# A change to a kernel

A Trainium2 kernel in raw Bass. Each change is traced through the code before it is run; then its result is given, and at the end why.

## The inputs

The reference program's inputs, by name, type and shape:

~~~text
x: float32 [3125, 128]
src: int32 [53125]
dst: int32 [53125]
L0_gnn_W: float32 [128, 128]
L0_gnn_b: float32 [128]
L0_gnn_gamma: float32 [128]
L0_gnn_beta: float32 [128]
L1_gnn_gcn_w: float32 [128, 128]
L1_gnn_gcn_b: float32 [128]
L1_gnn_gat_w: float32 [128, 256]
L1_gnn_att_src: float32 [2, 128]
L1_gnn_att_dst: float32 [2, 128]
L1_gnn_gat_b: float32 [128]
L1_gnn_ln_gamma: float32 [128]
L1_gnn_ln_beta: float32 [128]
L2_gnn_W: float32 [5, 256, 256]
L2_gnn_w_ih: float32 [768, 256]
L2_gnn_w_hh: float32 [768, 256]
L2_gnn_b_ih: float32 [768]
L2_gnn_b_hh: float32 [768]
L2_gnn_l0_w: float32 [256, 384]
L2_gnn_l0_b: float32 [256]
L2_gnn_l1_w: float32 [128, 256]
L2_gnn_l1_b: float32 [128]
L3_gnn_W_map: float32 [128, 128]
L3_gnn_b_map: float32 [128]
L3_gnn_W1: float32 [128, 64]
L3_gnn_att_src1: float32 [8, 8]
L3_gnn_att_dst1: float32 [8, 8]
L3_gnn_b1: float32 [64]
L3_gnn_W2: float32 [64, 128]
L3_gnn_att_src2: float32 [1, 128]
L3_gnn_att_dst2: float32 [1, 128]
L3_gnn_b2: float32 [128]
~~~

## The kernel

This version passes the check below. Parts that the changes do not touch are left out, as marked.

~~~python
from contextlib import ExitStack
import numpy as np
import concourse.bass as bass
from concourse import mybir
F32 = mybir.dt.float32
BF16 = mybir.dt.bfloat16
I32 = mybir.dt.int32
F16 = mybir.dt.float16
F32R = mybir.dt.float32r
ALU = mybir.AluOpType
ACT = mybir.ActivationFunctionType
AX = mybir.AxisListType
P = 128
# ... lines 14 to 16 left out
NT = -(-N // P)
# ... lines 18 to 24 left out
REAL = ET + NT - 1
KJ = 7
KP = 64
STEPS = KP * KJ
HEADS = 8
ROWS = 64 + HEADS
SUMS = ROWS + HEADS + 1
EG = 4
# ... lines 33 to 44 stand in the diff
EPS = 1e-5
S2 = 256
LAYERS = 5
W = 16
NW = 196
ND = NW * W
ROW = NT * W
# ... lines 52 to 57 left out
HRING = 8
# ... lines 59 to 71 left out
NGC = 8
GCN_TILES = (2, 3, 3, 3, 3, 3, 4, 4)
# ... lines 74 to 86 left out
class Chain:
    def __init__(self, nc, name):
        self.nc, self.name = nc, name
        self.done = nc.alloc_semaphore(name + "_done")
        self.landed = nc.alloc_semaphore(name + "_landed")
        self.fetched = nc.alloc_semaphore(name + "_fetched")
# ... lines 93 to 154 left out
def grid(ap, at, rows, width, pitch=EPR):
# ... lines 156 to 162 left out
class EdgeTables:
    def __init__(self, k, st, ps):
        nc = k.nc
        self.k, self.ps = k, ps
        sb = lambda name, shape, dt=F32: k.sb("tables_" + name, shape, dt, st)
# ... lines 168 to 184 left out
        self.add_f, self.over = sb("add_f", [1, STEPS]), sb("over", [1, 4, STEPS])
        self.tail = sb("tail", [P, 1])
        (self.drawn, self.loaded, self.made, self.stored, self.counted, self.fetched, self.kept, self.turned, self.taken,
         self.placed, self.ended) = (
            nc.alloc_semaphore("tables_" + n) for n in (
# ... lines 190 to 219 left out
    def vector_rows(self, e):
        k, ps, made = self.k, self.ps, self.made
# ... lines 222 to 243 left out
        e.tensor_scalar(self.tile_i[0:KP, :], ps[0:KP, 7, 480:480 + KJ], -1.0, None, ALU.add).then_inc(made, 1)
        e.tensor_scalar(self.tile_c[:], ps[0:KP, 7, 480:480 + KJ], -1.0, None, ALU.add)
        e.scalar_tensor_tensor(self.win_r[:], ps[0:1, 7, 0:STEPS], -1.0, self.step_row[0:1, :], ALU.mult, ALU.add).then_inc(made, 1)
        e.wait_ge(made, 8)
        e.tensor_tensor(self.win_c[:], self.step_c[:], self.tile_c[:], ALU.subtract)
        e.tensor_scalar(self.add_f[:], self.win_r[:], float(SUMS), float(SUMS), ALU.mult, ALU.add)
        e.tensor_scalar(k.tab_r[:], self.win_r[:], 3.0 * HEADS, 3.0 * HEADS, ALU.mult, ALU.add).then_inc(made, 1)
        e.wait_ge(made, 9)
        e.tensor_scalar(self.win128[:], self.win_c[:], float(P), None, ALU.mult).then_inc(made, 1)
        for b in range(4):
            inst = e.tensor_scalar(self.over[:, b, :], self.win_r[:], 6.0 * (b + 1) - 1.0, 512.0 - 6 * SUMS, ALU.is_ge, ALU.mult)
        inst.then_inc(self.placed, 1)
# ... lines 256 to 264 stand in the diff
        part = lambda n: self.rows[0:KP, :, n * P:(n + 1) * P]
        e.wait_ge(made, 10)
        e.wait_ge(self.fetched, 16 * KJ)
        for j in range(KJ):
            inst = e.tensor_scalar(self.place_r[:, j, :], self.rows[0:KP, j, P:2 * P], self.win128[:, j:j + 1], None, ALU.subtract)
        e.tensor_scalar(self.sf[:], part(0), -float(NSRC), None, ALU.add)
        e.tensor_tensor(self.bf[:], part(1), self.win128[:].unsqueeze(2).to_broadcast([KP, KJ, P]), ALU.subtract).then_inc(made, 1)
# ... lines 272 to 277 left out
        e.tensor_tensor(self.last_r[:], part(3), self.valid_r[:], ALU.mult).then_inc(made, 1)
        e.wait_ge(made, 14)
        e.tensor_scalar(k.cut[:, 0], self.start_r[:], -BIG, None, ALU.mult)
        e.tensor_scalar(k.cut[:, 1], self.last_r[:], -BIG, None, ALU.mult).then_inc(made, 1)
# ... lines 282 to 285 left out
        e.tensor_copy(self.any8[:], self.any_f[:].unsqueeze(3).to_broadcast([KP, 2, KJ, 8])).then_inc(made, 1)
    def vector_steps(self, e):
        k, ps = self.k, self.ps
# ... lines 289 to 298 left out
        for at in (slice(KP - 1, CHUNK_AT[-2], KP), slice(CHUNK_AT[-1] - 1, CHUNK_AT[-1])):
            e.scalar_tensor_tensor(k.last[:, at], k.valid[:, at], self.tail[:, 0:1], k.last[:, at], ALU.mult, ALU.max)
    def scalar_steps(self, e):
        k, ps = self.k, self.ps
# ... lines 303 to 307 left out
        ps = self.ps
# ... lines 309 to 316 left out
    def tensor_turn(self, e):
        ps, ident = self.ps, self.k.ident
# ... lines 319 to 327 left out
class SpansNorm:
    TILES = 21
    BIAS, STAT, MERGE, SPREAD, ROOT, INVERSE, SCALE = 3, 4, 15, 18, 20, 22, 24
    def __init__(self, k, st, rows):
        self.gamma, self.beta, self.bias = rows
        self.stats, self.both = k.sb("norm_stats", [P, NT, 6], F32, st), k.sb("norm_both", [P, NT, 2], F32, st)
# ... lines 334 to 337 left out
        self.steps, self.eased, self.added = (k.nc.alloc_semaphore("ends_" + n) for n in ("steps", "eased", "added"))
# ... lines 339 to 390 left out
class Kernel:
# ... lines 392 to 395 left out
    def name(self, what):
        self.count += 1
        return f"{what}_{self.count}"
    def sb(self, what, shape, dt=F32, stack=None, side=None):
        return (stack or self.stack).enter_context(self.nc.sbuf_tensor(self.name(what), shape, dt, side=side))
    def far(self, what, shape, dt=F32, stack=None):
        return self.sb(what, shape, dt, stack, "right")
    def dram(self, what, shape, dt=F32):
        return self.nc.dram_tensor(self.name(what), shape, dt, kind="Internal").ap()
    def psum(self, stack, shape=(P, 8, 512)):
        return stack.enter_context(self.nc.psum_tensor(self.name("psum"), list(shape), F32))
    def constants(self):
        sb = self.sb
        self.ident = sb("ident", [P, P])
        self.iota = sb("iota", [P, P])
        self.pidx = sb("pidx", [P, 1])
        self.ones = sb("ones", [P, P])
# ... lines 413 to 417 left out
        self.begun, self.begins = self.nc.alloc_semaphore("begun"), 0
# ... lines 419 to 439 left out
    def edge_places(self):
        self.row_2 = self.far("b2", [P, D])
        self.w_all2 = self.far("w2", [64, D + 2])
        self.w2, self.wa2 = self.w_all2[:, 0:D], self.w_all2[:, D:D + 2].rearrange("p (a h) -> p a h", a=2)
        self.edge_stack = ExitStack()
        far = lambda *a: self.far(*a, stack=self.edge_stack)
        self.edge_table = self.dram("edge_table", [NP, ROWS])
        self.edge_hx, self.edge_ad = far("edge_hx", [P, NT, ROWS]), far("edge_ad", [P, NT, HEADS])
# ... lines 448 to 453 stand in the diff
        self.last = far("last", [P, STEPS])
        self.cut = far("cut", [KP, 2, KJ, P], BF16)
        self.rows_start = far("rows_start", [8, STEPS])
        self.rows_last = far("rows_last", [8, STEPS])
    def adjacency(self, h, own, parts, norms, cols, ident_h, loaded):
        nc = self.nc
        self.adj = self.dram("adj", [P, NW, ROW], F16)
        st = ExitStack()
        keyt, lowt = self.sb("keyt", [P, BP], F32, st), self.sb("lowt", [P, LP], F16, st)
        route_r, until_r = self.sb("route_r", [1, LP], I32, st), self.sb("until_r", [1, NW], I32, st)
        node = self.sb("node", [P, NT], F32, st)
        tile_i, before = self.sb("node_tile", [P, NT], I32, st), self.sb("node_before", [P, NT], F32, st)
# ... lines 466 to 468 left out
        ps = self.psum(st)
# ... lines 470 to 482 left out
    def adjacency_tables(self, ps, keyt, lowt, route_r, until_r, iota_hot, iota_low, nodes, norm, fold, h, norms, first_w):
        nc = self.nc
        st = ExitStack()
        sb = lambda *a: self.sb(*a, stack=st)
# ... lines 487 to 502 left out
        (loaded, stored, fetched, counted, made, turned, taken, walls) = (nc.alloc_semaphore("pairs_" + n) for n in (
            "loaded", "stored", "fetched", "counted", "made", "turned", "taken", "walls"))
        drawn, nodes_in = nc.alloc_semaphore("pairs_drawn"), nc.alloc_semaphore("nodes_in")
        node, node_tile, before, dst_rows = nodes
# ... lines 507 to 512 left out
        stats, both = sb("first_stats", [P, NT, 6]), sb("first_both", [P, NT, 2])
        numbered, spread, compared, tiled, normed, rooted, listed = (nc.alloc_semaphore("nodes_" + n) for n in (
            "numbered", "spread", "compared", "tiled", "normed", "rooted", "listed"))
        flat = ps[:].rearrange("p b n -> p (b n)")
# ... lines 517 to 668 left out
    def adjacency_counts(self, ps, keyt, lowt, route_r, until_r, iota_hot, iota_low, nodes, norm, fold, h, first_w, own,
                         parts, norms, cols, ident_h, loaded):
        nc = self.nc
        st = ExitStack()
        hot = self.sb("count_hot", [P, HRING, ROW], F16, st)
# ... lines 674 to 676 left out
        blank, hots, made, evicted, freed = (nc.alloc_semaphore("counts_" + n) for n in (
# ... lines 678 to 680 left out
        flat = ps[:].rearrange("p b n -> p (b n)")
        node, node_tile, before, dst_rows = nodes
# ... lines 683 to 685 left out
        until, after = self.sb("node_until", [P, NT], F32, st), self.sb("node_after", [P, NT], F32, st)
        step_on = self.sb("node_step_on", [P, 2, P], F32, st)
        deg, root = self.sb("node_degree", [P, NT], F32, st), self.sb("node_root", [P, NT], F32, st)
        brought, under, summed, ended, moved, degree = (nc.alloc_semaphore("degree_" + n) for n in (
# ... lines 690 to 698 left out
        folds, kept = nc.alloc_semaphore("fold_made"), nc.alloc_semaphore("fold_kept")
# ... lines 700 to 709 left out
        with nc.Block() as block:
# ... lines 711 to 738 left out
            def _(e):
                def degrees(at):
# ... lines 741 to 768 left out
                    elif at > 2 * rounds + 6:
                        n, part = divmod(at - 2 * rounds - 7, 3)
# ... lines 771 to 900 left out
    def gcn_spans(self):
        ends = [P * sum(GCN_TILES[:c]) for c in range(NGC + 1)]
        spans = [(lo, min(ND, hi)) for lo, hi in zip(ends, ends[1:])]
        return spans, [[(t, min(P, hi - t * P)) for t in range(lo // P, -(-hi // P))] for lo, hi in spans]
    def gcn_first(self, parts, norms, x1, batch, load, cols, stream, ident_h, loaded, ahead):
        nc = self.nc
        st = ExitStack()
        ps = self.psum(st)
# ... lines 909 to 913 left out
        widened, streamed, taken, own_in, seen, normed, rooted, given, also = (
            nc.alloc_semaphore("first_" + n) for n in (
# ... lines 916 to 1002 left out
    def gcn_second(self, parts, out, ht, rows, weights, cols, stream, loaded, mixed, batch, first_stats, w1, ident_h, spent):
        nc = self.nc
        st = ExitStack()
        bias, gamma, beta = rows
        ps = self.psum(st)
        sums = self.sb("gcn_sums", [P, 2, GC], F32, st)
        stats, both = self.sb("gcn_stats", [P, NT, 6], F32, st), self.sb("gcn_both", [P, NT, 2], F32, st)
        scale, shift = self.sb("gcn_scale", [P, NT], F32, st), self.sb("gcn_shift", [P, NT], F32, st)
        widened, streamed, near, far, summed, turned, own_in, begun, steps, rooted, eased, back, kept = (
            nc.alloc_semaphore("second_" + n) for n in (
                "widened", "streamed", "near", "far", "summed", "turned", "own_in", "begun", "steps", "rooted", "eased", "back", "kept"))
        brought, laid, added, merged, roots, scaled, rows_v, rows_a, faced, featured, produced = (
            nc.alloc_semaphore("entry_" + n) for n in (
# ... lines 1016 to 1295 left out
        (low, _, _), (high, _, _) = self.lanes
        low.run(high, *others)
    def to_features(self, ps, h, ht, width=D):
        flat = ps[:].rearrange("p b n -> p (b n)")
# ... lines 1300 to 1311 left out
    def layer_norm(self, st, x, d, gamma=None, beta=None, taken=None):
        stats = taken if taken is not None else self.sb("stats", [P, NT, 6], F32, st)
        both = self.sb("mean_var", [P, NT, 2], F32, st)
# ... lines 1315 to 1344 left out
    def row(self, name, st, parts=P):
# ... lines 1346 to 1368 left out
    def edge_attend(self, finish, spare_g, spare_t):
        c = self.c
        st = ExitStack()
        table, hx, ad = self.edge_table, self.edge_hx, self.edge_ad
        high = self.sb("edge_high", [P, 2, NT, HEADS], F32, st)
        tab = self.sb("edge_tab", [P, NT, 3, HEADS], BF16, st)
        ps = self.psum(st)
# ... lines 1376 to 1386 left out
    def edge_chunks(self, ps, table, acc, ad, high, tab, spare_g, spare_t):
        nc = self.nc
        st = ExitStack()
        floor, minus, out_r, tab_r = self.floor, self.minus, self.out_r, self.tab_r
        begun = nc.alloc_semaphore("edge_begun")
        end, groups = len(CHUNKS) - 1, REAL // EG
        tiles = KP // SROWS
        free_g = spare_g[:].rearrange("p t w -> p (t w)")
        masked, logit, top = (free_g[:, n * KP * HEADS:(n + 1) * KP * HEADS].rearrange("p (s h) -> p s h", h=HEADS) for n in range(3))
        part = spare_t[:, 0:NT * SUMS].rearrange("p (t w) -> p t w", w=SUMS)
        fwd, bwd = (spare_t[:, NP - (n + 1) * tiles * P:NP - n * tiles * P].rearrange("p (i q) -> p i q", q=P) for n in range(2))
        rows = self.sb("edge_rows", [P, 2, KP, SUMS], F32, st)
        hot = self.sb("edge_hot", [P, KP, P], F32, st)
# ... lines 1400 to 1404 left out
        one = self.sb("edge_one", [P, RING, EG * P], F16, st)
        cut = self.sb("edge_cut", [P, 2, KJ, tiles, P], BF16, st)
        carry = self.sb("edge_carry", [HEADS, 2 * (KP + 2)], F32, st)
        chosen = self.sb("edge_chosen", [P, 2, tiles, SROWS], F32, st)
        carried = self.sb("edge_carried", [P, 2, tiles], F32, st)
        spread_rows = self.sb("edge_spread_rows", [KP, KP, HEADS], BF16, st)
        of_head = self.sb("edge_of_head", [P, HEADS], F32, st)
# ... lines 1412 to 1425 stand in the diff
        src_in = [nc.alloc_semaphore(f"edge_src_in{b}") for b in range(2)]
        flat = ps[:].rearrange("p b n -> p (b n)")
        by_line = ps[:, 5, :].rearrange("p (i q) -> p i q", i=tiles)
# ... lines 1429 to 1438 stand in the diff
        due = [min(groups, 60 + 10 * c) for c in range(end + 1)]
        assert all(EG * due[c] >= first_step[c] + size[c] for c in range(end + 1))
        assert all(-(-n // PART) == KP // PART for n in size)
        share = KP // PART
        share_of = lambda c, q: range(q * PART, min(size[c], (q + 1) * PART))
        half = KP // 2
        side = [c % 2 for c in range(end + 1)]
        row = lambda c: rows[:, side[c], 0:size[c], :]
        arrival = side
        landed = [16 * sum(by_pool[k] for k in range(c + 1) if arrival[k] == arrival[c]) for c in range(end + 1)]
        steps = lambda c: slice(first_step[c], first_step[c] + size[c])
# ... lines 1450 to 1455 left out
        pieces = [(way, i, lo, min(KJ, lo + 4)) for way in range(2) for i in range(tiles) for lo in range(0, KJ, 4)]
        with nc.Block() as block:
# ... lines 1458 to 1487 left out
            def _(e):
# ... lines 1489 to 1498 left out
                def find(share):
                    for m, lo, hi in share:
                        if lo == 0:
                            e.wait_ge(src_in[m % 2], 16 * (m // 2) + 16)
                        for t in range(lo, hi):
                            n = m * NT + t
                            if n >= RING:
                                e.wait_ge(pulled, n - RING + 1)
                            e.tensor_scalar(one[:, n % RING, :], src_wide[:, m % 2, :], self.tile_ids[:, t:t + 1], None,
                                            ALU.is_equal).then_inc(ones, 1)
                def draw(m):
                    c, s = batches[m]
                    e.wait_ge(pulled, (m + 1) * NT)
                    if c >= 2:
                        e.wait_ge(summed, share * (c - 1))
                    for j in range(2):
# ... lines 1515 to 1542 stand in the diff
                e.memset(carry[:], -BIG)
                e.memset(zero[:], 0.0)
                e.tensor_copy(tab[:, :, 0, :], ad[:])
                e.tensor_tensor(high[:, 0], ad[:], acc[:, :, 64:72], ALU.add).then_inc(begun, 1)
                e.wait_ge(split, 2)
                e.tensor_tensor(part[:, :, 0:ROWS], part[:, :, 0:ROWS], parts[:, :, 1, :], ALU.subtract).then_inc(begun, 1)
                e.wait_ge(begun, 2)
                e.memset(acc[:, :, 64:72], 1.0)
                e.scalar_tensor_tensor(high[:, 0], high[:, 0], NEG, high[:, 0], ALU.mult, ALU.max)
                e.tensor_tensor(ad[:], ad[:], tab[:, :, 0, :], ALU.subtract).then_inc(begun, 1)
                e.wait_ge(begun, 4)
                e.tensor_copy(tab[:, :, 1, :], ad[:]).then_inc(begun, 1)
                e.wait_ge(begun, 5)
                e.tensor_tensor(ad[:], ad[:], tab[:, :, 1, :], ALU.subtract).then_inc(begun, 1)
                e.wait_ge(begun, 6)
                e.tensor_copy(tab[:, :, 2, :], ad[:]).then_inc(begun, 1)
# ... lines 1559 to 1564 left out
                for c in range(end + 1):
# ... lines 1566 to 1583 left out
                    if c == 0:
                        e.wait_ge(packed, len(pieces))
                        e.wait_ge(copied, 2)
# ... lines 1587 to 1589 left out
                    for i, m, j, at in lines_of(c):
                        e.tensor_tensor_scan(fwd[0:m, i, :], cut[0:m, 0, j, at, :], by_line[0:m, i, :], -BIG, ALU.add, ALU.max)
                        inst = e.tensor_tensor_scan(bwd[0:m, i, ::-1], cut[0:m, 1, j, at, ::-1], by_line[0:m, i, ::-1], -BIG,
                                                    ALU.add, ALU.max)
                    inst.then_inc(first, 1)
                    e.wait_ge(first, 2 * c + 1)
                    of_steps = of_step[:].unsqueeze(1).to_broadcast([P, tiles, SROWS])
                    if c:
                        e.wait_ge(carried_in, 2 * c)
# ... lines 1599 to 1608 stand in the diff
                    e.wait_ge(carries_up, c + 1)
                    e.tensor_tensor(chosen[:].rearrange("p w i s -> p (w i) s"), back,
                                    of_step[:].unsqueeze(1).to_broadcast([P, 2 * tiles, SROWS]), ALU.mult).then_inc(carried_in, 1)
                    e.wait_ge(carried_in, 2 * c + 1)
                    e.tensor_reduce(carried[:], chosen[:], AX.X, ALU.add).then_inc(carried_in, 1)
                    e.wait_ge(carried_in, 2 * c + 2)
# ... lines 1615 to 1628 left out
                    e.tensor_tensor(top[:, 0:n], peak[:, 0:n], on_dst[:, steps(c), :], ALU.add).then_inc(falls, 1)
                    e.wait_ge(falls, 4 * c + 1)
                    e.scalar_tensor_tensor(top[:, 0:n], top[:, 0:n], NEG, top[:, 0:n], ALU.mult, ALU.max).then_inc(falls, 1)
                    e.wait_ge(falls, 4 * c + 2)
                    e.wait_ge(logits, 3 * c + 3)
                    e.tensor_tensor(logit[:, 0:n], logit[:, 0:n], top[:, 0:n], ALU.subtract).then_inc(falls, 1)
                    e.wait_ge(falls, 4 * c + 3)
# ... lines 1636 to 1672 stand in the diff
                        e.wait_ge(begun, 2 * n - 1)
                    e.copy(parts[:, :, n, :], part[:, :, 0:ROWS] if n else acc[:]).then_inc(split, 1)
                near(0)
                near(1)
                near(2)
                for n, (way, i, lo, hi) in enumerate(pieces):
                    e.wait_ge(spread, n + 1)
                    e.copy(cut[:, way, lo:hi, i, :], ps[:, n % 4, 0:(hi - lo) * P].rearrange("p (j q) -> p j q", q=P)).then_inc(packed, 1)
                for c in range(end + 1):
                    n = size[c]
                    for q in range(share):
                        if c and q == share - 1:
                            take(c - 1)
                        if c:
                            e.wait_ge(summed, share * (c - 1) + q + 1)
                        for s in share_of(c, q):
                            k = first_step[c] + s
                            inst = e.activation(hot[:, s, :], self.iota[:], ACT.Abs, bias=minus[:, k:k + 1])
                        inst.then_inc(hots, 1)
# ... lines 1692 to 1706 stand in the diff
                def pack(n):
                    way, i, lo, hi = pieces[n]
                    if n >= 4:
                        e.wait_ge(packed, n - 3)
                    e.matmul(ps[:, n % 4, 0:(hi - lo) * P], spread_rows[:, i * SROWS:(i + 1) * SROWS, :].rearrange("p s h -> p (s h)"),
                             self.cut[:, way, lo:hi, :].rearrange("p j q -> p (j q)"), start=True, stop=True).then_inc(spread, 1)
                def offsets(g, n, turn):
                    regs = tab_regs[2 * EG * turn:2 * EG * turn + n * EG]
                    e.load(regs, tab_r[0:1, g * EG:(g + n) * EG])
                    return [e.snap(r, min_val=0, max_val=3 * HEADS * (NT - 1)) for r in regs]
# ... lines 1717 to 1724 left out
                def pull(share):
                    for m, lo, hi in share:
                        if lo == 0:
                            if m:
                                e.wait_ge(drawn, m)
                            for b in (6, 7):
                                e.matmul(ps[:, b, 0:6 * ROWS], zero[:, 0:P], zero[:, 0:6 * ROWS], start=True, stop=False,
                                         skip_group_check=True)
                        for t in range(lo, hi):
                            e.wait_ge(ones, m * NT + t + 1)
                            for s in range(EG):
                                mm = e.matmul(ps[:, 6 + s // 2, (s % 2) * 3 * ROWS:(s % 2 + 1) * 3 * ROWS],
                                              one[:, (m * NT + t) % RING, s * P:(s + 1) * P],
                                              parts[:, t].rearrange("p n w -> p (n w)"), start=False, stop=t == NT - 1,
                                              skip_group_check=True)
                            mm.then_inc(pulled, 1)
                def line_up(c):
                    e.wait_ge(logits, 3 * c + 1)
                    for i, m, _, _ in lines_of(c):
                        mm = e.transpose(by_line[0:m, i, :], masked[:, i * SROWS:i * SROWS + m // HEADS, :].rearrange("p s h -> p (s h)"),
                                         self.ident[:])
                    mm.then_inc(lines, 1)
                def ends_of(c):
                    e.wait_ge(first, 2 * c + 2)
                    if c:
                        e.wait_ge(taken, c)
                    else:
                        e.wait_ge(copied, 2)
                    e.matmul(ends[0:HEADS, :, :].rearrange("p w s -> p (w s)"), of_head[:],
                             chosen[:].rearrange("p w i s -> p (w i s)"), start=True, stop=True).then_inc(ends_up, 1)
                def carries_of(c):
                    e.wait_ge(carries, c + 1)
                    e.matmul(small, to_heads[:].rearrange("p s h -> p (s h)"),
                             carry[:].rearrange("p (w x) -> p w x", w=2)[:, :, 0:KP], start=True, stop=True).then_inc(carries_up, 1)
                def peaks_of(c):
                    e.wait_ge(second, 2 * c + 2)
# ... lines 1761 to 1770 stand in the diff
                def sums(c):
                    drawing = len(of_chunk[c + 1])
                    slots = NT * drawing + 3 * (drawing - 1)
                    pulls_at = {}
                    for i, m in enumerate(of_chunk[c + 1]):
                        for t in range(NT):
                            s = 4 + (t + (NT + 3) * i) * (size[c] - 6) // max(slots, size[c] - 6)
                            pulls_at.setdefault(s, []).append((m, t, t + 1))
# ... lines 1779 to 1784 stand in the diff
                            e.wait_ge(hots, 2 * (share * c + s // PART) + 2)
                        if s == half:
                            e.wait_ge(marks, 3 * c + 3)
# ... lines 1788 to 1793 stand in the diff
                            mm.then_inc(summed, 1)
                        pulls = pulls_at.get(s, [])
                        pull(pulls)
                        if not pulls and half <= s < size[c] - 1:
                            self.keep_busy(e, ps[:, 5, :], 1)
                def look_ups(c):
                    lo = due[c - 1] if c else 0
                    pairs = [(g, min(2, due[c] - g)) for g in range(lo, due[c], 2)]
                    ahead = offsets(*pairs[0], 0) if pairs else None
                    for m, (g, n) in enumerate(pairs):
                        of = ahead
                        if m + 1 < len(pairs):
                            ahead = offsets(*pairs[m + 1], (m + 1) % 2)
                        for i in range(n):
                            if g + i < len(pieces):
                                pack(g + i)
                            look_up(g + i, of[i * EG:(i + 1) * EG])
                e.wait_ge(copied, 1)
                e.wait_ge(split, 3)
                for m in of_chunk[0]:
                    pull([(m, 0, NT)])
                e.wait_ge(drawn, len(of_chunk[0]))
                e.wait_ge(begun, 7)
# ... lines 1817 to 1835 stand in the diff
        st = ExitStack()
        w, wa = weights
        kdim = w.shape[0]
        h1 = self.sb("gat_h", [P, NT, heads, D + 1], F32, st)
        y = ht[:].rearrange("p (t w) -> p t w", w=D)
# ... lines 1841 to 1845 left out
        ps = self.psum(st)
# ... lines 1847 to 1849 left out
    def dense_weights(self, ps, h1, y, node_a, q, as2, as8, b4, shift, ident_h, wide_d, ht, w_all, wa, heads, load, norm):
        nc = self.nc
        st = ExitStack()
# ... lines 1853 to 1859 left out
        ends = total + 2 - heads
# ... lines 1861 to 1870 left out
        high = self.sb("gat_high", [P, heads, nt], F32, st)
# ... lines 1872 to 1889 left out
        most, turned, small, spread, rowed, widened, copied, primed, relus, lowered, exps, weighed, summed, inverse, kept, own, ready, given, terms, step, reach, reached = (
            nc.alloc_semaphore(self.name("gat_" + n)) for n in names)
        loaded = [nc.alloc_semaphore(self.name(f"gat_loaded{b}")) for b in range(ring)]
        also = nc.alloc_semaphore(self.name("gat_also")) if load else None
# ... lines 1894 to 1898 left out
        def ahead(g):
# ... lines 1900 to 1912 left out
        with nc.Block() as block:
# ... lines 1914 to 1926 left out
            def _(e):
# ... lines 1928 to 1955 left out
                def settle(u, n):
                    k = len(tiles[u])
                    at = slice(tiles[u][0][0], tiles[u][0][0] + k)
                    now, top, left = high[:, :, 0:k], peak[:, :, 0:k], r2[:, :, 0:k]
                    part, by_tile = r2_parts[:, 0:k, :, :], left.rearrange("p h t -> p t h")
# ... lines 1961 to 2134 left out
            def _(e):
# ... lines 2136 to 2150 left out
                def lower(g):
# ... lines 2152 to 2155 left out
                    e.matmul(ps[:, 4 + g % 3, 0:width(u)], pick[:, h, :], r2_rows[:, u % 2, 0:width(u)], start=False, stop=False,
                             skip_group_check=True).then_inc(lowered, 1)
# ... lines 2158 to 2213 left out
    def gcn_layers(self):
        c, ins = self.c, self.ins
        st = ExitStack()
# ... lines 2217 to 2234 left out
        ahead = [self.nc.alloc_semaphore(f"second_loaded{s}") for s in range(2)]
        line = lambda v: v.rearrange("h c -> (h c)") if len(v.shape) == 2 else v
        def load(e, done):
            for t, n in ((w1, "L1_gnn_gcn_w"), (w, "L1_gnn_gat_w")):
                e.dma_start(t[:], ins[n]).then_inc(done, 16)
            for j, n in enumerate(("L1_gnn_att_src", "L1_gnn_att_dst")):
                e.dma_start(att[:, j, :], line(ins[n]).partition_broadcast(P)).then_inc(done, 16)
            for t, n in zip(self.rows_1, ("gcn_b", "ln_gamma", "ln_beta", "gat_b")):
                e.dma_start(t[:], line(ins["L1_gnn_" + n]).partition_broadcast(P)).then_inc(done, 16)
            return 8
# ... lines 2245 to 2256 left out
    def two_head_layer(self, ht, weights):
# ... lines 2258 to 2265 left out
        def finish(y):
            steps, eased, added = norm.steps, norm.eased, norm.added
            rest = slice(norm.TILES, NT)
            pieces = (slice(0, 7), slice(7, 14), slice(14, norm.TILES), rest)
# ... lines 2270 to 2315 left out
        def load(e, done):
            for j in range(2):
                e.dma_start(self.whh[:, j, :], self.ins["L2_gnn_w_hh"][j * P:(j + 1) * P, :]).then_inc(done, 16)
            for t, name in ((self.bih, "L2_gnn_b_ih"), (self.bhh, "L2_gnn_b_hh")):
                for j in range(6):
                    e.dma_start(t[:, j:j + 1], self.ins[name][j * P:(j + 1) * P].rearrange("(p a) -> p a", a=1)).then_inc(done, 16)
            e.wait_ge(done, 14 * 16)
# ... lines 2323 to 2327 left out
    def gated_layer(self):
        nc = self.nc
        st = ExitStack()
# ... lines 2331 to 2336 left out
        ahead = nc.alloc_semaphore("dense_ahead")
# ... lines 2338 to 2353 left out
        ps = self.psum(loop)
# ... lines 2355 to 2359 left out
        ps = self.psum(mlp)
# ... lines 2361 to 2365 left out
        (hidden, hidden_in, final, final_in, turned, x_in, rest, given, folds, got, folded, added, stated, merged, spread, rooted,
         inverse, scaled, normed, back, kept, products, tabled, written) = (nc.alloc_semaphore("mlp_" + n) for n in (
            "hidden", "hidden_in", "final", "final_in", "turned", "x_in", "rest", "given", "folds", "got", "folded", "added",
            "stated", "merged", "spread", "rooted", "inverse", "scaled", "normed", "back", "kept", "products", "tabled", "written"))
        pieces = [(lo, min(ND, lo + 4 * P)) for lo in range(0, ND, 4 * P)]
# ... lines 2371 to 2378 left out
        both, wide_b = self.sb("w1_wa", [P, ROWS + HEADS], F32, mlp), self.sb("wide_b_map", [P, P], F32, mlp)
# ... lines 2380 to 2404 left out
        with nc.Block() as block:
# ... lines 2406 to 2497 left out
            def _(e):
                def ease(q):
# ... lines 2500 to 2591 left out
    def gated_steps(self, ps, state, parts, brz, cols, stream, folded, work, load_dense, away):
        nc = self.nc
        st = ExitStack()
# ... lines 2595 to 2601 left out
        widened, streamed, summed, made, reset, update, tanhs, steps, turned, high, low, weights = (
            nc.alloc_semaphore("gates_" + w) for w in (
                "widened", "streamed", "summed", "made", "reset", "update", "tanh", "steps", "turned", "high", "low", "weights"))
        loaded = [nc.alloc_semaphore(f"gates_loaded{b}") for b in range(2)]
        blank, moments, rooted, eased_v, eased_a, given, filled, front, back, x_away, state_away = (
            nc.alloc_semaphore("entry_" + w) for w in (
# ... lines 2608 to 2610 left out
        flat = ps[:].rearrange("p b n -> p (b n)")
        both = self.sb("gate_both", [P, NT, 2], F32, st)
# ... lines 2613 to 2616 left out
        drawn = lambda q: (2 + 2 * (q % 3)) * 512
# ... lines 2618 to 2633 left out
        with nc.Block() as block:
# ... lines 2635 to 2749 left out
            def _(e):
# ... lines 2751 to 2773 left out
                def split(layer, k):
# ... lines 2775 to 2837 left out
            def _(e):
# ... lines 2839 to 2874 left out
                def split(layer, k):
# ... lines 2876 to 2914 left out
        st = ExitStack()
# ... lines 2916 to 2972 left out
~~~

## The check

Each version is built for the chip and then run in the instruction-level simulator with its race detector on. The run must end, and the outputs must be finite and agree with the reference within bounds. A version can fail by a data race, a semaphore race, a deadlock, NaN or inf, wrong values, a read of memory that it has not written, or a refusal by the build. The simulator fills memory that was never written with NaN and refuses most reads of bytes that still belong to an earlier tile.

## Change 1, to the kernel above

~~~diff
--- before.py
+++ after.py
@@ -33,12 +33,12 @@
 SROWS = P // HEADS
 CHUNKS = (64, 64, 64, 64, 64, 64, 56)
 DRAWN = (4, 8, 8, 8, 8, 8, 8)
-HEAD = 12
 NSRC = NP // 2 - 32
 RING = 12
 PRING = 6
 HRING_T = 3
 PART = 16
+HELD_AT = 4
 CHUNK_AT = tuple(sum(CHUNKS[:c]) for c in range(len(CHUNKS)))
 BIG = 1e30
 NEG = 0.2
@@ -256,9 +256,10 @@
         e.wait_ge(self.placed, 1)
         e.tensor_tensor(self.over[:, 0:2, :], self.over[:, 0:2, :], self.over[:, 2:4, :], ALU.add).then_inc(self.placed, 1)
         e.tensor_scalar(self.tail[:], k.pidx[:], P - 1.0, None, ALU.is_equal)
-        e.wait_ge(self.placed, 2)
+        e.tensor_copy(k.part_r[:], self.add_f[:, 0:STEPS:KP]).then_inc(self.placed, 1)
+        e.wait_ge(self.placed, 3)
         e.tensor_tensor(self.add_f[:], self.add_f[:], self.over[:, 0, :], ALU.add).then_inc(self.placed, 1)
-        e.wait_ge(self.placed, 3)
+        e.wait_ge(self.placed, 4)
         e.tensor_tensor(k.out_r[:], self.add_f[:], self.over[:, 1, :], ALU.add)
     def vector_places(self, e):
         k, made = self.k, self.made
@@ -448,6 +449,7 @@
         self.row_1 = far("b1", [P, 64])
         self.fold_1, self.fold_b = far("fold_1", [P, ROWS + HEADS]), far("fold_b", [P, ROWS + HEADS])
         self.out_r, self.tab_r = far("edge_out_r", [1, STEPS], I32), far("edge_tab_r", [1, STEPS], I32)
+        self.part_r = far("edge_part_r", [1, KJ], I32)
         self.floor, self.minus = far("edge_floor", [P, STEPS]), far("edge_minus", [P, STEPS])
         self.src_idx = far("src_idx", [P, STEPS], I32)
         self.valid = far("valid", [P, STEPS])
@@ -1412,14 +1414,17 @@
         of_step = self.sb("edge_of_step", [P, SROWS], F32, st)
         to_heads = self.sb("edge_to_heads", [HEADS, SROWS, HEADS], F32, st)
         gone = self.sb("edge_gone", [P, NT], F32, st)
+        node_col = self.sb("edge_node_col", [P, 1], F32, st)
+        fix = self.sb("edge_fix", [1, SUMS], F32, st)
+        ease = self.sb("edge_ease", [1, HEADS], F32, st)
         fall = self.sb("edge_fall", [P, 2, NT, HEADS], F32, st)
         zero = self.sb("edge_zero", [P, 512], BF16, st)
         names = ("hots_t", "products", "added", "logits", "lines", "first", "ends_up", "carries", "carries_up", "carried_in",
                  "second", "peaks_up", "falls", "weights", "filled", "marks", "hots", "summed", "taken", "present", "eased", "joined",
-                 "copied", "spread", "packed", "ones", "pulled", "drawn", "split")
+                 "copied", "spread", "packed", "ones", "pulled", "drawn", "split", "passed", "node_up", "node_in", "held", "eases", "fixed", "fixes")
         (hots_t, products, added, logits, lines, first, ends_up, carries, carries_up, carried_in,
          second, peaks_up, falls, weights, filled, marks, hots, summed, taken, present, eased, joined,
-         copied, spread, packed, ones, pulled, drawn, split) = (
+         copied, spread, packed, ones, pulled, drawn, split, passed, node_up, node_in, held, eases, fixed, fixes) = (
             nc.alloc_semaphore("edge_" + n) for n in names)
         fetched = [nc.alloc_semaphore(f"edge_fetched{b}") for b in range(2)]
         place_in = [nc.alloc_semaphore(f"edge_place_in{b}") for b in range(PRING)]
@@ -1429,10 +1434,14 @@
         peak = ps[:, 5, :].rearrange("p (s h) -> p s h", h=HEADS)
         weight = peak
         small = ps[:, 4, SUMS + 3:SUMS + 3 + P]
+        held_row = ps[0:1, 7, 0:SUMS]
+        node_up_to = ps[:, 6, 0:1]
+        held_heads = held_row[:, 0:64].rearrange("p (h c) -> p h c", h=HEADS)
         ends = small.rearrange("p (w s) -> p w s", w=2)
         back = small.rearrange("p (n s) -> p n s", s=SROWS)
         product = lambda g: ps[:, 5 + g % 3, 0:EG * 3 * HEADS]
         size, first_step = CHUNKS, CHUNK_AT
+        assert all(at == KP * c for c, at in enumerate(first_step))
         by_pool = [size[c] - DRAWN[c] for c in range(end + 1)]
         batches = [(c, s) for c in range(end + 1) for s in range(by_pool[c], size[c], EG)]
         of_chunk = [[m for m, (k, _) in enumerate(batches) if k == c] for c in range(end + 1)] + [[], []]
@@ -1515,28 +1524,40 @@
                         of = ps[:, 6 + j, 0:6 * ROWS].rearrange("p (s n w) -> p s w n", n=3, w=ROWS)
                         inst = e.tensor_reduce(row(c)[:, s + 2 * j:s + 2 * j + 2, 0:ROWS], of, AX.X, ALU.add)
                     inst.then_inc(drawn, 1)
-                def join_most(c):
-                    e.wait_ge(taken, c + 1)
+                def join_most():
+                    e.wait_ge(taken, end + 1)
                     e.tensor_scalar(gone[:], part[:, :, SUMS - 1], -1.0, BIG, ALU.add, ALU.mult).then_inc(present, 1)
-                    e.wait_ge(present, 4 * c + 1)
-                    if c:
-                        e.wait_ge(joined, 2 * c)
+                    e.wait_ge(present, 1)
                     e.tensor_tensor(fall[:, 1], part[:, :, 72:80], per_node(gone[:]), ALU.add).then_inc(present, 1)
-                    e.wait_ge(present, 4 * c + 2)
-                    e.tensor_tensor(high[:, (c + 1) % 2], high[:, c % 2], fall[:, 1], ALU.max).then_inc(present, 1)
-                    e.wait_ge(present, 4 * c + 3)
-                    e.tensor_tensor(fall[:, 0], high[:, c % 2], high[:, (c + 1) % 2], ALU.subtract)
-                    e.tensor_tensor(fall[:, 1], fall[:, 1], high[:, (c + 1) % 2], ALU.subtract).then_inc(present, 1)
-                def join_sums(c):
-                    e.wait_ge(eased, c + 1)
-                    if c:
-                        e.wait_ge(joined, 2 * c)
+                    e.wait_ge(present, 2)
+                    e.tensor_tensor(high[:, 1], high[:, 0], fall[:, 1], ALU.max).then_inc(present, 1)
+                    e.wait_ge(present, 3)
+                    e.tensor_tensor(fall[:, 0], high[:, 0], high[:, 1], ALU.subtract)
+                    e.tensor_tensor(fall[:, 1], fall[:, 1], high[:, 1], ALU.subtract).then_inc(present, 1)
+                def join_sums():
+                    e.wait_ge(eased, 1)
                     e.tensor_tensor(by_head(acc[:, :, 0:64]), by_head(acc[:, :, 0:64]), channels(fall[:, 0]), ALU.mult)
                     e.tensor_tensor(by_head(part[:, :, 0:64]), by_head(part[:, :, 0:64]), channels(fall[:, 1]), ALU.mult)
                     e.tensor_tensor(acc[:, :, 64:72], acc[:, :, 64:72], fall[:, 0], ALU.mult)
                     e.tensor_tensor(part[:, :, 64:72], part[:, :, 64:72], fall[:, 1], ALU.mult).then_inc(joined, 1)
-                    e.wait_ge(joined, 2 * c + 1)
+                    e.wait_ge(joined, 1)
                     e.tensor_tensor(acc[:], acc[:], part[:, :, 0:72], ALU.add).then_inc(joined, 1)
+                def ease_held(c):
+                    e.wait_ge(held, c)
+                    e.wait_ge(falls, 4 * c + 2)
+                    if c > 1:
+                        e.wait_ge(fixed, c - 1)
+                    e.tensor_tensor(ease[:], held_row[:, 72:80], top[0:1, 0, :], ALU.subtract).then_inc(passed, 1)
+                    e.wait_ge(passed, 3 * (c - 1) + 2)
+                    e.tensor_scalar(ease[:], ease[:], 0.0, None, ALU.min).then_inc(passed, 1)
+                def fix_held(c):
+                    e.wait_ge(eases, c)
+                    if c > 1:
+                        e.wait_ge(fixes, c - 1)
+                    e.scalar_tensor_tensor(fix[:, 0:64].rearrange("p (h c) -> p h c", h=HEADS),
+                                           ease[:].unsqueeze(2).to_broadcast([1, HEADS, 8]), -1.0, held_heads, ALU.add, ALU.mult)
+                    e.scalar_tensor_tensor(fix[:, 64:72], ease[:], -1.0, held_row[:, 64:72], ALU.add, ALU.mult)
+                    e.tensor_scalar(fix[:, 72:SUMS], held_row[:, 72:SUMS], -1.0, None, ALU.mult).then_inc(fixed, 1)
                 e.tensor_copy(spread_rows[:], self.ident[0:KP, 0:KP].unsqueeze(2).to_broadcast([KP, KP, HEADS])).then_inc(copied, 1)
                 e.wait_ge(split, 1)
                 e.tensor_tensor(part[:, :, 0:ROWS], acc[:], parts[:, :, 0, :], ALU.subtract).then_inc(begun, 1)
@@ -1599,10 +1620,14 @@
                     e.tensor_tensor(chosen[:, 0], fwd[:, :, P - 1].unsqueeze(2).to_broadcast([P, tiles, SROWS]), of_steps, ALU.mult)
                     e.tensor_tensor(chosen[:, 1], bwd[:, :, 0].unsqueeze(2).to_broadcast([P, tiles, SROWS]), of_steps,
                                     ALU.mult).then_inc(first, 1)
+                    if c:
+                        e.wait_ge(carries_up, c)
+                        e.tensor_copy(carry[:, 0:1], carry[:, KP:KP + 1]).then_inc(passed, 1)
+                        e.wait_ge(passed, 3 * (c - 1) + 1)
                     e.wait_ge(ends_up, c + 1)
                     if n < KP:
                         e.memset(carry[:, KP + 1 + n:KP + 2 + n], -BIG)
-                    e.tensor_tensor_scan(carry[:, 1:n + 1], self.rows_start[:, steps(c)], ends[0:HEADS, 0, 0:n], -BIG,
+                    e.tensor_tensor_scan(carry[:, 1:n + 1], self.rows_start[:, steps(c)], ends[0:HEADS, 0, 0:n], carry[:, 0:1],
                                          ALU.add, ALU.max)
                     e.tensor_tensor_scan(carry[:, KP + 1:KP + 1 + n][:, ::-1], self.rows_last[:, steps(c)][:, ::-1],
                                          ends[0:HEADS, 1, 0:n][:, ::-1], -BIG, ALU.add, ALU.max).then_inc(carries, 1)
@@ -1636,37 +1661,35 @@
                     e.scalar_tensor_tensor(logit[:, 0:n], logit[:, 0:n], 0.0, per_step(floor[:, steps(c)]), ALU.min, ALU.add).then_inc(falls, 1)
                     e.tensor_copy(row(c)[:, :, 80], self.last[:, steps(c)])
                     e.tensor_tensor(row(c)[:, :, 72:80], top[:, 0:n], per_step(self.last[:, steps(c)]), ALU.mult).then_inc(marks, 1)
+                    if c:
+                        ease_held(c)
                     e.wait_ge(weights, c + 1)
                     for at in (slice(0, half), slice(half, n)):
                         e.tensor_tensor(by_head(row(c)[:, at, 0:64]), by_head(row(c)[:, at, 0:64]), channels(weight[:, at]),
                                         ALU.mult).then_inc(marks, 1)
+                        if c and at.start == 0:
+                            fix_held(c)
                     ahead = of_chunk[c + 1]
                     if ahead:
-                        find([(ahead[0], 0, HEAD)])
-                    if c:
-                        join_most(c - 1)
-                    if ahead:
-                        find([(ahead[0], HEAD, NT)])
-                    if c:
-                        join_sums(c - 1)
+                        find([(ahead[0], 0, NT)])
                     for m, then in zip(ahead, ahead[1:]):
-                        find([(then, 0, HEAD)])
+                        find([(then, 0, RING)])
                         draw(m)
-                        find([(then, HEAD, NT)])
+                        find([(then, RING, NT)])
                     if ahead:
                         draw(ahead[-1])
-                join_most(end)
-                join_sums(end)
+                join_most()
+                join_sums()
             @block.scalar
             def _(e):
                 def take(c):
                     e.wait_ge(summed, share * (c + 1))
                     if c:
-                        e.wait_ge(joined, 2 * c)
+                        e.wait_ge(held, c)
                     e.copy(part[:, 0:24, :].rearrange("p (b t) w -> p b (t w)", b=4), ps[:, 0:4, 0:6 * SUMS])
                     e.copy(part[:, 24, :], ps[:, 4, 0:SUMS]).then_inc(taken, 1)
-                def ease_off(c):
-                    e.wait_ge(present, 4 * c + 4)
+                def ease_off():
+                    e.wait_ge(present, 4)
                     e.activation(fall[:], fall[:], ACT.Exp).then_inc(eased, 1)
                 def near(n):
                     if n:
@@ -1692,15 +1715,22 @@
                         e.wait_ge(hots, 2 * (share * c + q) + 1)
                         at = slice(share_of(c, q)[0], share_of(c, q)[-1] + 1)
                         e.activation(hot[:, at, :], hot[:, at, :], ACT.Relu, bias=self.ones[:, 0:1], scale=-1.0).then_inc(hots, 1)
+                    if c:
+                        e.wait_ge(node_up, c)
+                        e.copy(node_col[:], node_up_to).then_inc(node_in, 1)
                     e.wait_ge(falls, 4 * c + 4)
                     e.activation(weight[:, 0:n], logit[:, 0:n], ACT.Exp).then_inc(weights, 1)
                     e.activation(row(c)[:, :, 64:72], logit[:, 0:n], ACT.Exp).then_inc(filled, 1)
                     if c:
-                        ease_off(c - 1)
+                        e.wait_ge(passed, 3 * c)
+                        e.activation(ease[:], ease[:], ACT.Exp).then_inc(eases, 1)
                 take(end)
-                ease_off(end)
+                ease_off()
             @block.tensor
             def _(e):
+                first_regs = [e.alloc_register(self.name("edge_first_reg"))]
+                part_regs = [e.alloc_register(self.name("edge_part_reg"))]
+                flat_part = part.rearrange("p t w -> p (t w)")
                 out_regs = [e.alloc_register(self.name("edge_out_reg")) for _ in range(4)]
                 tab_regs = [e.alloc_register(self.name("edge_tab_reg")) for _ in range(4 * EG)]
                 flat_tab = tab[:].rearrange("p t n h -> p (t n h)")
@@ -1761,10 +1791,22 @@
                     for i, m, _, _ in lines_of(c):
                         mm = e.transpose(ps[:, 5, i * P:i * P + m], fwd[0:m, i, :], self.ident[0:m, 0:m])
                     mm.then_inc(peaks_up, 1)
-                def clear(c):
-                    if c == 0:
-                        e.wait_ge(packed, len(pieces))
-                    e.wait_ge(carried_in, 2 * c + 1)
+                def node_of(c):
+                    e.wait_ge(hots, 2 * share * c + 2)
+                    if c > 1:
+                        e.wait_ge(node_in, c - 1)
+                    e.transpose(node_up_to, hot[0:1, 0, :], self.ident[0:1, 0:1]).then_inc(node_up, 1)
+                def hold(c):
+                    e.load(part_regs, self.part_r[0:1, c:c + 1])
+                    at = e.snap(part_regs[0], min_val=0, max_val=SUMS * (NT - 1))
+                    e.wait_ge(node_in, c)
+                    e.wait_ge(taken, c)
+                    if c > 1:
+                        e.wait_ge(fixed, c - 1)
+                    e.matmul(held_row, node_col[:], flat_part[:, bass.ds(at, SUMS)], start=True, stop=True).then_inc(held, 1)
+                def clear():
+                    e.wait_ge(packed, len(pieces))
+                    e.wait_ge(carried_in, 1)
                     for b in range(5):
                         n = 6 * SUMS if b < 4 else SUMS
                         e.matmul(ps[:, b, 0:n], zero[:, 0:P], zero[:, 0:n], start=True, stop=False, skip_group_check=True)
@@ -1779,6 +1821,9 @@
                     assert all(s < size[c] - 1 for s in pulls_at)
                     e.wait_ge(marks, 3 * c + 2)
                     e.wait_ge(filled, c + 1)
+                    if c:
+                        e.load(first_regs, out_r[0:1, first_step[c]:first_step[c] + 1])
+                        to_first = e.snap(first_regs[0], min_val=0, max_val=4 * 512)
                     for s in range(size[c]):
                         k = first_step[c] + s
                         if s % PART == 0:
@@ -1788,6 +1833,10 @@
                         if k % 4 == 0:
                             e.load(out_regs, out_r[0:1, k:k + 4])
                             to = [e.snap(r, min_val=0, max_val=4 * 512) for r in out_regs]
+                        if c and s == HELD_AT:
+                            e.wait_ge(fixed, c)
+                            e.matmul(flat[:, bass.ds(to_first, SUMS)], hot[0:1, 0, :], fix[:], start=False, stop=False,
+                                     skip_group_check=True).then_inc(fixes, 1)
                         mm = e.matmul(flat[:, bass.ds(to[k % 4], SUMS)], hot[:, s, :], row(c)[:, s, :], start=False,
                                       stop=False, skip_group_check=True)
                         if s % PART == PART - 1 or s == size[c] - 1:
@@ -1817,19 +1866,24 @@
                 for c in range(end + 1):
                     look_ups(c)
                     line_up(c)
+                    if c:
+                        node_of(c)
                     ends_of(c)
                     carries_of(c)
+                    if c:
+                        hold(c)
                     peaks_of(c)
-                    clear(c)
+                    if c == 0:
+                        clear()
                     sums(c)
                     if of_chunk[c + 1]:
                         e.wait_ge(drawn, of_chunk[c + 1][-1] + 1)
-                for r in out_regs + tab_regs:
+                for r in out_regs + tab_regs + part_regs + first_regs:
                     e.free_register(r)
         nc.clear_and_free_semaphores([
             hots_t, products, added, logits, lines, first, ends_up, carries, carries_up, carried_in,
             second, peaks_up, falls, weights, filled, marks, hots, summed, taken, present, eased, joined,
-            copied, spread, packed, ones, pulled, drawn, split, begun] + fetched + place_in + src_in)
+            copied, spread, packed, ones, pulled, drawn, split, passed, node_up, node_in, held, eases, fixed, fixes, begun] + fetched + place_in + src_in)
         st.close()
     def dense_attend(self, ht, weights, heads, finish, load=None, norm=None):
         c = self.c
~~~

### Trace

1. Hunks in order.
- Constants: `HEAD` goes and `HELD_AT = 4` comes.
- Tables: `k.part_r` is copied from `add_f` and `placed` shifts by one.
- New buffers: `part_r` [1,7] I32, `node_col` [P,1], `fix` [1,81], `ease` [1,8], and seven semaphores.
- PSUM: `held_row` is bank 7, partition 0, columns 0:81. `node_up_to` is bank 6, column 0.
- Vector: one join at the end, `ease_held`, `fix_held`, and a carry copied across chunks.
- Scalar: `take` waits on `held`; it gains the `node_col` copy and an exp of `ease`.
- Tensor: `node_of`, `hold`, `clear` once only, and a correction matmul at s = 4.

2. Tables. `placed` runs as follows: the `over` ops give 1, the sum 2, the copy to `part_r` 3, the `add_f` update 4. The waits are 1, 3 and 4. The in-place write of `add_f` therefore follows the completed copy. The copy's source was ready at `made` 9, already waited for. `0:448:64` gives 7 values, and before `over` is added each is 81 × tile, at most 1944 = `SUMS * (NT - 1)`. Other waits on `placed` may stand in omitted lines.

3. Sizes. 81 = 64 + 8 + 8 + 1, so `fix[:, 72:SUMS]` has 9 columns and fills the rest. Chunk starts 0, 64, ..., 384 satisfy the new assert. SBUF growth is a few hundred bytes per partition.

4. Carry. At c = 1, `carry[:, 0:1]` was read by the carries matmul of chunk 0; `wait_ge(carries_up, c)` closes that. The source column 64 is the last value of the 64-step forward scan, and the backward half starts at 65. All chunks before the last have 64 steps. The copy raises `passed` to 1 at c = 1, 4 at c = 2 and 16 at c = 6, matching `3 * (c - 1) + 1`. At c = 0 column 0 still holds `-BIG`.

5. Dependency cycle at c = 1? Scalar runs its hots, with `take(0)` at q = 3, then waits for `node_up` 1. Tensor waits logits 4, then in `node_of` hots 2·4·1 + 2 = 10, the first share. Neither needs the scalar copy. `hold(1)` then waits `node_in` 1 and `taken` 1, both already ahead. Vector receives carries and peaks, reaches falls 8, and runs `ease_held` with `held` 1. Scalar's exp of logits needs falls 8 only; it then takes `passed` 3 and gives `eases` 1. Vector marks the first half and runs `fix_held`. Tensor enters `sums` on marks 5 and meets `fixed` 1 at s = 4. No cycle. At c = 6, `take(5)` wants `held` 5, supplied before `sums(5)`.

6. Removed join waits. `find([(ahead[0], 0, NT)])` now issues 25 comparisons through 12 slots. Tensor frees slots from s = 4 onward, needing only chunk-c hots and marks 3c+3, both issued before `find`. For the next batch, slot number (m+1)·25 + 11 waits `pulled` ≥ (m+1)·25, which is all of batch m. That matches the following `draw(m)`.

7. Does a pull overwrite `held_row`? Pulls start at s ≥ 4, after the step's matmul. The branch `if c and s == HELD_AT` waits `fixed` c first, and `fixed` follows every vector read of bank 7. Bank 6: `hold` waits `node_in` c, so the scalar read ended. Earlier reads of `product` in banks 6 and 7 are gated by `logits` through omitted vector lines; `line_up` relies on them too, but its bank 5 may not prove the last two products read. That stays partly open.

8. `part`. `take(c)` writes it after `held` c, so `hold(c)` has read it. `hold(c)` waits `taken` c. Sums of chunk c come after `hold(c)`, so they do not collide with scalar's read of banks 0–4. `ends_of` also waits `taken` for bank 4. The last join waits `taken` 7.

9. Written bits. Only chunk 0 clears banks 0–4. Does anything reset them later? `pack` uses banks 0–3 with start=True, but its 16 pieces lie inside the first 60 groups and `clear` waits `packed`. Bank 4 differs: `ends_of` and `carries_of` write `small` with start=True for every c. The Trainium skill's PSUM page says such a matmul clears bits over the whole bank in the quadrants written, here all four. Tile 24 shares that bank at columns 0:81.

10. Consequence of step 9. Data is not erased, so only tile 24's first matmul afterwards overwrites. That loses something only if tile 24 was summed in an earlier chunk. Steps run in destination order over about 440 steps and 25 tiles; tile 24 holds 3125 − 3072 = 53 nodes, so with roughly even degrees about 8 steps near step 432. Chunk 6 starts at 384. Its first tile-24 matmul overwrites zeros and the rest accumulate. The values survive for such a graph.

11. Correction algebra. Lane 0 of the first step names the node; if that edge belongs to the previous tile, its hot row is zero. `held_row` is that node's previous sums. `ease` = min(old − new, 0), exponentiated, and (exp − 1)·held rescales columns 0:72. Columns 72:81 get −held, removing the old maximum and mark so the new chunk's mark stands alone. A new node has held = 0, giving fix = 0. The carried maximum makes new ≥ old for a continuing node.

12. Operands. The transpose is [1,128] to [128,1] with a 1×1 identity. `hold` contracts 128 rows to one. The correction has K = 1, M = 128. `fix_held` takes one PSUM input per instruction. `ease` and `fix` reuse wait on `fixed` c−1 and `fixes` c−1. `hot[0:1, 0, :]` is read at s = 4, before the `summed` at s = 15 that frees it.

13. Final join. `present` reaches 1, 2, 3, 4; `ease_off` waits 4; `joined` 1 precedes the final add. `high[:, 1]` is also where the old seven rounds ended.

14. No certain fault appears. The riskiest change is the single `clear` beside start=True writes in bank 4; it holds because tile 24 falls entirely in the last chunk. The riskiest new access is bank 7, closed by `e.wait_ge(fixed, c)` at `HELD_AT`. The remaining doubt is the omitted product reads and omitted waits on changed counts. The forecast is a pass.

Verdict before the run: it passes the check (chance of passing: 77 in 100).

### Result

The version passed the check. It also gave the right result on a Trainium2 chip.

## Why change 1 passed

A near version failed with a data race:

~~~text
PsumBankConflict: PSUM bank conflict (core 0): PE WRITE(psum_862) and the earlier Activation READ(psum_862) both use PSUM bank 4, partitions 0-31, and nothing orders them: the earlier instruction is Activation instruction #1838 and engine PE is only synchronized with Activation instructions through #1802.
Prior Instruction I-32739 : ACT TensorCopy out=[dt.float32@ht3_859_set+1944:[[3200, 128], [1, 81]]] in=[dt.float32@psum_862_set+2048:[[4096, 128], [1, 81]]]  update:S[edge_taken]++1
[cut]
~~~

From that version to this one:

~~~diff
--- before.py
+++ after.py
@@ -39,5 +39,5 @@
 HRING_T = 3
 PART = 16
-HELD_AT = 8
+HELD_AT = 4
 CHUNK_AT = tuple(sum(CHUNKS[:c]) for c in range(len(CHUNKS)))
 BIG = 1e30
@@ -1435,5 +1435,6 @@
         weight = peak
         small = ps[:, 4, SUMS + 3:SUMS + 3 + P]
-        held_row = ps[0:1, 4, 216:216 + SUMS]
+        held_row = ps[0:1, 7, 0:SUMS]
+        node_up_to = ps[:, 6, 0:1]
         held_heads = held_row[:, 0:64].rearrange("p (h c) -> p h c", h=HEADS)
         ends = small.rearrange("p (w s) -> p w s", w=2)
@@ -1717,5 +1718,5 @@
                     if c:
                         e.wait_ge(node_up, c)
-                        e.copy(node_col[:], ps[:, 4, 300:301]).then_inc(node_in, 1)
+                        e.copy(node_col[:], node_up_to).then_inc(node_in, 1)
                     e.wait_ge(falls, 4 * c + 4)
                     e.activation(weight[:, 0:n], logit[:, 0:n], ACT.Exp).then_inc(weights, 1)
@@ -1776,5 +1777,7 @@
                 def ends_of(c):
                     e.wait_ge(first, 2 * c + 2)
-                    if c == 0:
+                    if c:
+                        e.wait_ge(taken, c)
+                    else:
                         e.wait_ge(copied, 2)
                     e.matmul(ends[0:HEADS, :, :].rearrange("p w s -> p (w s)"), of_head[:],
@@ -1793,5 +1796,5 @@
                     if c > 1:
                         e.wait_ge(node_in, c - 1)
-                    e.transpose(ps[:, 4, 300:301], hot[0:1, 0, :], self.ident[0:1, 0:1]).then_inc(node_up, 1)
+                    e.transpose(node_up_to, hot[0:1, 0, :], self.ident[0:1, 0:1]).then_inc(node_up, 1)
                 def hold(c):
                     e.load(part_regs, self.part_r[0:1, c:c + 1])
~~~

The easiest break is bank 4. `take(c - 1)` on the scalar engine reads `ps[:, 4, 0:SUMS]` while the tensor queue enters chunk c, whose `ends_of(c)` writes `small` in the same bank. In this version the first bank-4 write of chunk c comes after `e.wait_ge(taken, c)` in `ends_of`. `node_of(c)`, which runs earlier, writes `node_up_to` in bank 6.

The near version had neither protection. Its `ends_of` waited on `first` and, when `c == 0`, on `copied`, but never on `taken`, and `node_of` transposed into `ps[:, 4, 300:301]` after `hots` 8c+2. The scalar engine gives that count at the first share, whereas `take(c - 1)` runs at q = 3. The message names that read: [1, 81] from `psum_862_set+2048`, updating `edge_taken`. It does not name the tensor write. It is likely the transpose, the chunk's first write in bank 4, or else the `ends_of` matmul.

The columns are disjoint, but the rule, from the message and the Trainium skill's PSUM page, goes by bank and quadrant. The kernel before change 1 also had the `taken` wait in `ends_of`.

Moving `held_row` to bank 7 puts it where pulls write. `HELD_AT = 4` places `wait_ge(fixed, c)` before the first pull, at s = 4 or later. With 8, a pull could reach bank 7 before that wait (not run).

The trace in hindsight. The forecast was right. Step 8 decides it with "`ends_of` also waits `taken` for bank 4", but no step says why `node_up_to` must stay out of bank 4; step 14 names another risk there.

Step 6, "needing only chunk-c hots and marks 3c+3", is false: `sums` also waits marks 3c+2, `filled` c+1 and `fixed` c. Vector issues both its counts before `find`.

Step 9, "here all four", is false for `ends_of`: it writes 8 partitions, one quadrant. `carries_of` writes 128.

Steps 10 and 11 guess at destination order and the zero hot row from left-out lines. The result settles step 7's `product` doubt and step 2's counts for this run, not bank 4's bits for a graph whose tile 24 starts before chunk 6.

To carry over. When a change adds tensor-engine writes to a PSUM bank that the scalar engine evacuates, check that the first such write in program order follows the evacuation's semaphore, even at disjoint columns. When a held row moves into a bank that later matmuls reuse, check that the wait for its last reader precedes the first reuse.
